# Reordering the last three pairs' schedule across all engines, with the two normalised-token buffers swapped and an extra activation-table preload

A Trainium2 kernel in raw Bass, reviewed for correctness before it was run.

## The reference

~~~python
import numpy as np
import jax
import jax.numpy as jnp
def _softmax(x, axis=-1):
    return jax.nn.softmax(x, axis=axis)
def _gelu(x):
    return jax.nn.gelu(x, approximate=True)
def _silu(x):
    return jax.nn.silu(x)
def _sigmoid(x):
    return jax.nn.sigmoid(x)
def _layernorm(x, axis=-1, eps=1e-05):
    m = jnp.mean(x, axis=axis, keepdims=True)
    v = jnp.var(x, axis=axis, keepdims=True)
    return (x - m) / jnp.sqrt(v + eps)
def _scatter_add(tgt, idx, src, axis=0):
    return tgt.at[idx].add(src)
def _segment_sum(src, seg, n):
    return jax.ops.segment_sum(src, seg, n)
kernel_name = 'mk_vit_tower_cls_d1_tok_img768_r4_34ed23'
def setup_inputs(seed: int=0):
    np.random.seed(seed)
    _w = jnp.asarray
    def _rec_inputs():
        import jax
        import jax.numpy as jnp
        _rk = jax.random.key(seed)
        x = -0.00016672 + 0.999947 * jax.random.normal(jax.random.fold_in(_rk, 1), (16, 128, 128, 3), jnp.float32)
        cls_tok = 0.02 * jax.random.normal(jax.random.fold_in(_rk, 5), (1, 1, 192), jnp.float32)
        return (x, cls_tok)
    x, cls_tok = _rec_inputs()
    def _L0_tok_setup():
        import jax, jax.numpy as jnp
        import numpy as np
        PATCH = 16
        D_MODEL = 192
        def _patchify(imgs, p):
            B, H, Wd, C = imgs.shape
            nh, nw = (H // p, Wd // p)
            x = imgs.reshape(B, nh, p, nw, p, C)
            x = x.transpose(0, 1, 3, 2, 4, 5)
            return x.reshape(B, nh * nw, p * p * C)
        key = jax.random.key(seed)
        k1, k2 = jax.random.split(key)
        B, H, W_, C = (64, 96, 96, 3)
        imgs = jax.random.normal(k1, (B, H, W_, C), dtype=jnp.float32)
        patch_dim = PATCH * PATCH * C
        W = jax.random.normal(k2, (patch_dim, D_MODEL), dtype=jnp.float32) * (1.0 / np.sqrt(patch_dim))
        b = jnp.zeros((D_MODEL,), dtype=jnp.float32)
        return {'imgs': imgs, 'W': W, 'b': b}
    _L0_tok_all = _L0_tok_setup()
    _L0_tok_in = {k: v for k, v in _L0_tok_all.items() if k in ('W', 'b')}
    del _L0_tok_all
    def _L0_attn_setup():
        import jax, jax.numpy as jnp
        import numpy as np
        D_IN = 192
        N_HEADS = 12
        HEAD_DIM = 192 // N_HEADS
        B, S = (4, 512)
        key = jax.random.key(seed)
        ks = jax.random.split(key, 10)
        sc = 0.02
        x = jax.random.normal(ks[0], (B, S, D_IN), dtype=jnp.float32)
        Wq = jax.random.normal(ks[1], (N_HEADS, D_IN, HEAD_DIM), dtype=jnp.float32) * sc
        Wk = jax.random.normal(ks[2], (N_HEADS, D_IN, HEAD_DIM), dtype=jnp.float32) * sc
        Wv = jax.random.normal(ks[3], (N_HEADS, D_IN, HEAD_DIM), dtype=jnp.float32) * sc
        bq = jax.random.normal(ks[4], (N_HEADS, HEAD_DIM), dtype=jnp.float32) * sc
        bk = jax.random.normal(ks[5], (N_HEADS, HEAD_DIM), dtype=jnp.float32) * sc
        bv = jax.random.normal(ks[6], (N_HEADS, HEAD_DIM), dtype=jnp.float32) * sc
        Wo = jax.random.normal(ks[7], (N_HEADS * HEAD_DIM, N_HEADS * HEAD_DIM), dtype=jnp.float32) * sc
        bo = jax.random.normal(ks[8], (N_HEADS * HEAD_DIM,), dtype=jnp.float32) * sc
        return {'x': x, 'Wq': Wq, 'Wk': Wk, 'Wv': Wv, 'bq': bq, 'bk': bk, 'bv': bv, 'Wo': Wo, 'bo': bo}
    _L0_attn_all = _L0_attn_setup()
    _L0_attn_in = {k: v for k, v in _L0_attn_all.items() if k in ('Wq', 'Wk', 'Wv', 'bq', 'bk', 'bv', 'Wo', 'bo')}
    del _L0_attn_all
    def _L0_ffn_setup():
        import jax, jax.numpy as jnp
        import numpy as np
        EPS = 1e-06
        def l2_normalize(x, axis):
            norm = jnp.sqrt(jnp.square(x).sum(axis=axis, keepdims=True))
            return x * (1.0 / (norm + EPS))
        key = jax.random.key(seed)
        ks = jax.random.split(key, 8)
        b, m, d = (32, 256, 192)
        n, p = (8, 4)
        h = d // 8
        X = jax.random.normal(ks[0], (b, m, d), dtype=jnp.float32)
        std_slot = float(np.sqrt(2.0 / (d + n * p)))
        slot_params = jax.random.normal(ks[1], (d, n, p), dtype=jnp.float32) * std_slot
        scale = jnp.ones((), dtype=jnp.float32)
        W_down = jax.random.normal(ks[2], (n, d, h), dtype=jnp.float32) * float(np.sqrt(1.0 / d))
        b_down = jnp.zeros((n, h), dtype=jnp.float32)
        W_up = jax.random.normal(ks[3], (n, h, d), dtype=jnp.float32) * float(np.sqrt(1.0 / h))
        b_up = jnp.zeros((n, d), dtype=jnp.float32)
        return {'X': X, 'slot_params': slot_params, 'scale': scale, 'W_down': W_down, 'b_down': b_down, 'W_up': W_up, 'b_up': b_up}
    _L0_ffn_all = _L0_ffn_setup()
    _L0_ffn_in = {k: v for k, v in _L0_ffn_all.items() if k in ('slot_params', 'scale', 'W_down', 'b_down', 'W_up', 'b_up')}
    del _L0_ffn_all
    return {'x': x, 'cls_tok': cls_tok, 'L0_tok_W': _L0_tok_in['W'], 'L0_tok_b': _L0_tok_in['b'], 'L0_attn_Wq': _L0_attn_in['Wq'], 'L0_attn_Wk': _L0_attn_in['Wk'], 'L0_attn_Wv': _L0_attn_in['Wv'], 'L0_attn_bq': _L0_attn_in['bq'], 'L0_attn_bk': _L0_attn_in['bk'], 'L0_attn_bv': _L0_attn_in['bv'], 'L0_attn_Wo': _L0_attn_in['Wo'], 'L0_attn_bo': _L0_attn_in['bo'], 'L0_ffn_slot_params': _L0_ffn_in['slot_params'], 'L0_ffn_scale': _L0_ffn_in['scale'], 'L0_ffn_W_down': _L0_ffn_in['W_down'], 'L0_ffn_b_down': _L0_ffn_in['b_down'], 'L0_ffn_W_up': _L0_ffn_in['W_up'], 'L0_ffn_b_up': _L0_ffn_in['b_up']}
def reference(x, cls_tok, L0_tok_W, L0_tok_b, L0_attn_Wq, L0_attn_Wk, L0_attn_Wv, L0_attn_bq, L0_attn_bk, L0_attn_bv, L0_attn_Wo, L0_attn_bo, L0_ffn_slot_params, L0_ffn_scale, L0_ffn_W_down, L0_ffn_b_down, L0_ffn_W_up, L0_ffn_b_up):
    import jax
    import jax.numpy as jnp
    def _L0_tok_ref(imgs, W, b):
        import jax, jax.numpy as jnp
        import numpy as np
        PATCH = 16
        D_MODEL = 192
        def _patchify(imgs, p):
            B, H, Wd, C = imgs.shape
            nh, nw = (H // p, Wd // p)
            x = imgs.reshape(B, nh, p, nw, p, C)
            x = x.transpose(0, 1, 3, 2, 4, 5)
            return x.reshape(B, nh * nw, p * p * C)
        x = _patchify(imgs, PATCH)
        return jnp.einsum('bnd,de->bne', x, W) + b
    def _L0_attn_ref(x, Wq, Wk, Wv, bq, bk, bv, Wo, bo):
        import jax, jax.numpy as jnp
        import numpy as np
        D_IN = 192
        N_HEADS = 12
        HEAD_DIM = 192 // N_HEADS
        B, S = (4, 512)
        b, n, _ = x.shape
        q = jnp.einsum('bnd,hdk->bhnk', x, Wq) + bq[None, :, None, :]
        k = jnp.einsum('bnd,hdk->bhnk', x, Wk) + bk[None, :, None, :]
        v = jnp.einsum('bnd,hdk->bhnk', x, Wv) + bv[None, :, None, :]
        scores = jnp.einsum('bhqk,bhsk->bhqs', q, k)
        causal = jnp.tril(jnp.ones((n, n), dtype=bool))
        scores = jnp.where(causal[None, None, :, :], scores, -jnp.inf)
        scale = 1.0 / jnp.sqrt(jnp.asarray(HEAD_DIM, dtype=scores.dtype))
        weights = jax.nn.softmax(scores * scale, axis=-1)
        ctx = jnp.einsum('bhqs,bhsk->bhqk', weights, v)
        ctx = ctx.transpose(0, 2, 1, 3).reshape(b, n, N_HEADS * HEAD_DIM)
        return ctx @ Wo + bo
    def _L0_ffn_ref(X, slot_params, scale, W_down, b_down, W_up, b_up):
        import jax, jax.numpy as jnp
        import numpy as np
        EPS = 1e-06
        def l2_normalize(x, axis):
            norm = jnp.sqrt(jnp.square(x).sum(axis=axis, keepdims=True))
            return x * (1.0 / (norm + EPS))
        b, m, d = X.shape
        _, n, p = slot_params.shape
        Xn = l2_normalize(X, axis=-1)
        sp = l2_normalize(slot_params, axis=1) * scale
        logits = jnp.einsum('bmd,dnp->bmnp', Xn, sp)
        D = jax.nn.softmax(logits, axis=1)
        C = jax.nn.softmax(logits.reshape(b, m, n * p), axis=2).reshape(b, m, n, p)
        X_tilde = jnp.einsum('bmd,bmnp->bnpd', Xn, D)
        H = jax.nn.gelu(jnp.einsum('bnpd,ndh->bnph', X_tilde, W_down) + b_down[None, :, None, :], approximate=False)
        Y_tilde = jnp.einsum('bnph,nhd->bnpd', H, W_up) + b_up[None, :, None, :]
        Y = jnp.einsum('bnpd,bmnp->bmd', Y_tilde, C)
        return Y
    h = _L0_tok_ref(x, L0_tok_W, L0_tok_b)
    h = jnp.concatenate([jnp.broadcast_to(cls_tok, (h.shape[0], 1, h.shape[2])), h], axis=1)
    h = h + _L0_attn_ref(_layernorm(h, axis=-1), L0_attn_Wq, L0_attn_Wk, L0_attn_Wv, L0_attn_bq, L0_attn_bk, L0_attn_bv, L0_attn_Wo, L0_attn_bo)
    h = h + _L0_ffn_ref(_layernorm(h, axis=-1), L0_ffn_slot_params, L0_ffn_scale, L0_ffn_W_down, L0_ffn_b_down, L0_ffn_W_up, L0_ffn_b_up)
    return h
_drawn_inputs = setup_inputs
def setup_inputs(seed=0):
    import zlib
    import numpy as np
    out = dict(_drawn_inputs(seed))
    spreads = {'L0_tok_b': (0.0, 0.1), 'L0_ffn_b_down': (0.0, 0.419), 'L0_ffn_b_up': (0.0, 0.1)}
    factors = {'cls_tok': 4.011,
     'L0_attn_Wq': 8.0,
     'L0_attn_Wk': 8.0,
     'L0_attn_bq': 62.227,
     'L0_attn_bk': 64.0,
     'L0_attn_bv': 8.0,
     'L0_attn_bo': 2.668,
     'L0_ffn_slot_params': 8.0,
     'L0_ffn_W_down': 8.0,
     'L0_ffn_W_up': 2.984}
    for name, (base, spread) in spreads.items():
        noise = np.random.default_rng([zlib.crc32(name.encode()), seed]).standard_normal(out[name].shape)
        drawn = base * np.exp(spread * noise) if base else spread * noise
        out[name] = jnp.asarray(drawn.astype(out[name].dtype))
    for name, factor in factors.items():
        out[name] = (out[name] * factor).astype(out[name].dtype)
    return out
~~~

## The kernel before

This version passed the check below.

Parts that the change does not touch are left out, as marked.

~~~python
from contextlib import ExitStack
import concourse.bass as bass
from concourse import mybir
F32 = mybir.dt.float32
BF16 = mybir.dt.bfloat16
ALU = mybir.AluOpType
ACT = mybir.ActivationFunctionType
AX = mybir.AxisListType
B, NPATCH, D, PIX = 16, 64, 192, 768
HEADS, HD = 12, 16
TOK = NPATCH + 1
EXPERTS, SLOTS, HID = 8, 4, 24
NS = EXPERTS * SLOTS
PAIRS = B // 2
KC = 2
DC = D // KC
PC = PIX // 128
HC = HEADS // KC
HP = HEADS // 2
HPC = HP // KC
VW = 2 * HD + 2
QW = 32
NG = EXPERTS // 4
GROUPS = B // 4
EARLY_IMAGES = B - 4
ACT_HEADS = 3
SM_SCALE = HD ** -0.5
LN_EPS = 1e-5
L2_EPS = 1e-6
MASKED = -1e30
FIELDS_A = [("cls", D), ("btok", D), ("bq", KC), ("bk", KC), ("scale", 1)]
FIELDS_B = [("wq", KC * D), ("wk", KC * D), ("wv", KC * D)]
FIELDS_D = [("bo", D), ("bv", D)]
FIELDS_C = [("wo", KC * D), ("slots", KC * NS), ("wdown", KC * EXPERTS * QW), ("wup", NG * D), ("bdown", NG), ("bup", D)]
# ... lines 35 to 42 left out
def vit_tower_kernel(nc, xt, wtok, pack_a, pack_b, pack_d, pack_c, out_tok, out_cls):
    with ExitStack() as ctx:
        def sb(name, shape, dt=F32):
            return ctx.enter_context(nc.sbuf_tensor(name, shape, dt))
        def sem(name):
            return ctx.enter_context(nc.semaphore(name))
# ... lines 49 to 104 left out
        ln2_s = sb("ln2_s", [128, 7])
        xn = sb("xn", [128, D])
        xn_last = sb("xn_last", [128, D])
        xn_t = sb("xn_t", [DC, KC, 129])
        c_max = sb("c_max", [128, 1])
# ... lines 110 to 127 left out
        c_rstd = sb("c_rstd", [64, 2])
        cls_ln = sb("cls_ln", [64, D])
        cls_ln_t = sb("cls_ln_t", [DC, KC, 64])
        cls_v = sb("cls_v", [64, D])
        cls_v_heads = sb("cls_v_heads", [HEADS, HP, VW])
        cls_v_t = sb("cls_v_t", [DC, KC, 64])
        cls_h = sb("cls_h", [64, D])
        c2_bn = sb("c2_bn", [64, 6])
        c2_mv = sb("c2_mv", [64, 2])
        c2_s = sb("c2_s", [64, 7])
        cls_xn = sb("cls_xn", [64, D])
        cls_xn_t = sb("cls_xn_t", [DC, KC, 64])
        cc_max = sb("cc_max", [64, 1])
        cc_exp = sb("cc_exp", [64, NS])
        cc_sum = sb("cc_sum", [64, 1])
        cc_inv = sb("cc_inv", [64, 1])
        cc = sb("cc", [64, 4, NS])
        cls_comb_t = sb("cls_comb_t", [128, GROUPS, B])
        cls_out = sb("cls_out", [B, D])
        idle = sb("idle", [128, 2 * 128], BF16)
        table = sb("table", [128, 3])
        bank = [ctx.enter_context(nc.psum_tensor(f"bank{i}", [128, 512], F32)) for i in (4, 5, 6, 7)]
        s_ps = ctx.enter_context(nc.psum_tensor("s_ps", [128, KC, 512], F32))
        pt_ps = ctx.enter_context(nc.psum_tensor("pt_ps", [128, 2, 512], F32))
        qx_ps, kl_ps, vm_ps, o_ps = bank
        cls_ps = pt_ps[:, 0, :]
        cls_end_ps = s_ps[:, 1, :]
        tok_first_ps, tok_second_ps = vm_ps, s_ps[:, 0, :]
        hid_ps = s_ps[:, 0, :]
        ys_bank = [s_ps[:, 1, :], pt_ps[:, 0, :], pt_ps[:, 1, :], vm_ps]
        y_bank = [o_ps, pt_ps[:, 0, :], pt_ps[:, 1, :]]
        yc_ps = s_ps[:, 1, :]
        last_context_ps, last_norm2_ps = pt_ps[:, 0, :], pt_ps[:, 1, :]
        in_next, in_a, in_b, in_c, in_d = (sem(n) for n in ("in_next", "in_a", "in_b", "in_c", "in_d"))
        in_first, in_wt = [sem("in_first_0"), sem("in_first_1")], [sem("in_wt_0"), sem("in_wt_1")]
        const_a, hidden_zero, slot_step, cls_step = (sem(n) for n in ("const_a", "hidden_zero", "slot_step", "cls_step"))
        idle_ready, cls_values, cls_bo, cls_xn_col, slot_inv_ready = (sem(n) for n in (
            "idle_ready", "cls_values", "cls_bo", "cls_xn_col", "slot_inv_ready"))
        (tok_done, ln1t_done, qk_done, v_done, s_done, pta_done, ptb_done, pv_done, ot_done, wo_done, xnt_done,
         ll_done, dc_done, xx_done) = (sem(n) for n in (
             "tok_done", "ln1t_done", "qk_done", "v_done", "s_done", "pta_done", "ptb_done", "pv_done", "ot_done",
             "wo_done", "xnt_done", "ll_done", "dc_done", "xx_done"))
        (h_ready, hbo_ready, ln1_step, ln1t_ready, q_ready, k_ready, km_act_ready, km_dve_ready, v_ready, smax_ready, ssub_ready,
         probs_ready, pta_ready, ptb_ready, pinv_ready, ctx_ready, ctxt_ready, h1_ready, ln2_step, xnt_ready,
         cmax_ready, cexp_ready, cinv_ready, comb_ready, dmax_ready, dexp_ready, dinv_ready, disp_ready,
         dcls_ready, dispt_ready, combt_ready, slots_ready) = (sem(n) for n in (
             "h_ready", "hbo_ready", "ln1_step", "ln1t_ready", "q_ready", "k_ready", "km_act_ready", "km_dve_ready",
             "v_ready",
             "smax_ready", "ssub_ready", "probs_ready", "pta_ready", "ptb_ready", "pinv_ready", "ctx_ready",
             "ctxt_ready", "h1_ready", "ln2_step", "xnt_ready", "cmax_ready", "cexp_ready", "cinv_ready",
             "comb_ready", "dmax_ready", "dexp_ready", "dinv_ready", "disp_ready", "dcls_ready", "dispt_ready",
             "combt_ready", "slots_ready"))
        passed = sem("passed")
        hid_done, hid_ready, ys_done, ys_ready, y_done, y_ready, yc_done, yc_ready, out_sp, out_act = (sem(n) for n in (
            "hid_done", "hid_ready", "ys_done", "ys_ready", "y_done", "y_ready", "yc_done", "yc_ready",
            "out_sp", "out_act"))
        SLOT_STEPS = 10
        WAIT_INPUTS, WAIT_NORM1, WAIT_COPY, WAIT_NORM2, WAIT_ROUTING = (
            15, 8, 6, 13, 20)
        IDENT, POWERS, HEAD_MASK, CAUSAL, CLS_HEADS, SLOT_MASK, CONSTANTS = 2, 5, 8, 12, 15, 18, 23
        LN1_STEPS, LN2_STEPS = 5, 7
        names = ("stats mean var_eps rstd ln ln_turned ln_t v_ps v v_heads v_turned v_t wo_ps h".split()
                 + [f"norm2_{i}" for i in range(1, LN2_STEPS)]
                 + "xn xn_turned xn_t logits max exp inv comb comb_turned comb_t".split())
        CLS = {name: i + 1 for i, name in enumerate(names)}
        def has(eng, s, n):
            if not isinstance(n, int) or n > 0:
                eng.wait_ge(s, n)
        def settled(eng):
            eng.sem_inc(passed, 1)
        def capped(n):
            return min(n, PAIRS) if isinstance(n, int) else n
        def all_slots(eng, run):
            run(1)
            with eng.Fori(2, PAIRS - 2) as t:
                run(t)
        EARLY_CHUNKS = 4
        PC_PARTS = [slice(0, PC // 2), slice(PC // 2, PC)]
        block = ctx.enter_context(nc.Block())
# ... lines 207 to 223 left out
        def _(pool):
# ... lines 225 to 261 left out
            def residual(p):
                pool.wait_ge(h_ready, p + 1)
                pool.tensor_tensor(h_all[:, p, :], h_tok[:, :], b_o, ALU.add).then_inc(hbo_ready, 1)
            def norm2_powers(p):
                power(ln2_s[:, 2:4], ln2_s[:, 0:2], powers[:, 1:3], ln2_step, LN2_STEPS * p + 3)
            def cls_share(p):
                pool.wait_ge(disp_ready, p + 1)
                has(pool, xx_done, p)
                settled(pool)
                pool.tensor_scalar(disp_cls[:, :], ident[0:64, 0:64], disp[:, 128:129], None,
                                   ALU.mult).then_inc(dcls_ready, 1)
            def slot(t):
                norm2_powers(t - 1)
                norm1_power(t + 2)
                residual(t + 2)
                cls_share(t - 1)
            norm1_power(0)
            power(c_rstd[:, 1:2], c_rstd[:, 0:1], powers[0:64, 0:1], cls_step, CLS["var_eps"])
            pool.wait_ge(in_d, 16)
            residual(0)
            norm1_power(1)
            residual(1)
            late_masks()
            power(slot_ss[:, :, :], slot_ss[:, :, :], halves[:, :, :], slot_step, 6)
            power(c2_s[:, 2:4], c2_s[:, 0:2], powers[0:64, 1:3], cls_step, CLS["norm2_3"])
            norm1_power(2)
            residual(2)
            all_slots(pool, slot)
            norm2_powers(PAIRS - 3)
            cls_share(PAIRS - 3)
            norm2_powers(PAIRS - 2)
            norm2_powers(PAIRS - 1)
            cls_share(PAIRS - 2)
            cls_share(PAIRS - 1)
        @block.tensor
        def _(pe):
            mm, tr = pe.matmul, pe.transpose
            def two_transposes(dst, src, rows):
                for kc in range(KC):
                    last = tr(dst[0:DC, kc * rows:(kc + 1) * rows], src[0:rows, kc * DC:(kc + 1) * DC],
                              ident[0:rows, 0:rows])
                return last
            def two_chunks(dst, lhs, rhs, first=True):
                for kc in range(KC):
                    last = mm(dst, lhs(kc), rhs(kc), start=first and kc == 0, stop=kc == KC - 1)
                return last
            def keep_clock(n, bank):
                for _ in range(n):
                    mm(bank[:, 0:2 * 128], idle[:, 0:128], idle[:, :], start=True, stop=True)
            def cls_part(result):
                if result == "ln_turned":
# ... lines 313 to 326 left out
                if result == "xn_turned":
                    pe.wait_ge(cls_step, CLS["xn"])
                    pe.wait_ge(q_ready, 2)
                    two_transposes(qx_ps, cls_xn, 64).then_inc(cls_step, 1)
                if result == "logits":
                    two_chunks(cls_end_ps[0:64, 0:NS], lambda k: cls_xn_t[:, k, :], lambda k: slot_dirs[:, k, 0, :])\
                        .then_inc(cls_step, 1)
# ... lines 334 to 337 left out
            def queries_and_keys(p, early):
# ... lines 339 to 342 left out
                for m in range(KC):
                    q_rhs = lambda k: ln1_t[:, k, :, 1:TOK]
                    k_rhs = lambda k: ln1_t[:, k, :, :]
                    two_chunks(qx_ps[0:DC, m * 128:(m + 1) * 128], lambda k: w_q[:, k, m * DC:(m + 1) * DC], q_rhs)
                    last = two_chunks(kl_ps[0:DC, m * 2 * TOK:(m + 1) * 2 * TOK],
                                      lambda k: w_k[:, k, m * DC:(m + 1) * DC], k_rhs)
                last.then_inc(qk_done, 1)
            def embedding(p, bank, first=False, chunks=range(PC)):
                if chunks.start == 0:
                    if not first:
                        pe.wait_ge(in_next, 16 * p)
                    has(pe, slots_ready, p - 3)
                    has(pe, v_ready, p - 1)
                x = xt_first if first else xt_next
                for c in chunks:
# ... lines 358 to 394 left out
            def context(p, early):
                pe.wait_ge(ptb_ready, p + 1)
                if early:
                    has(pe, h1_ready, p)
                    pe.wait_ge(v_ready, p + 1)
                if early and p == 0:
                    pe.wait_ge(cls_values, 1)
# ... lines 402 to 416 left out
            def projection(p, early):
# ... lines 418 to 420 left out
                two_chunks(o_ps[:, 0:D], lambda k: ctx_t[:, k, :], lambda k: w_o[:, k, :]).then_inc(wo_done, 1)
            def turn_norm2(p, tokens, bank):
                pe.wait_ge(ln2_step, LN2_STEPS * (p + 1))
                has(pe, q_ready, capped(p + 3))
                two_transposes(bank, tokens, 128).then_inc(xnt_done, 1)
            def logits(p, early):
                pe.wait_ge(xnt_ready, p + 1)
                if early:
# ... lines 429 to 435 left out
                two_chunks(kl_ps[0:64, 64:64 + 129],
                           lambda k: slot_dirs[:, k, :, :].rearrange("p b s -> p (b s)"),
                           lambda k: xn_t[:, k, :], first=False).then_inc(ll_done, 1)
            def turn_weights(p):
                pe.wait_ge(disp_ready, p + 1)
                settled(pe)
                tr(qx_ps[:, 128:256], comb[:, :, :, :].rearrange("p c b s -> p (c b s)"), ident[:, :])
                tr(qx_ps[:, 0:64], disp[:, 0:128], ident[0:64, 0:64]).then_inc(dc_done, 1)
            def slot_inputs(p, tokens):
                pe.wait_ge(dispt_ready, p + 1)
                pe.wait_ge(dcls_ready, p + 1)
                has(pe, v_ready, capped(p + 3))
                for kc in range(KC):
                    mm(vm_ps[0:DC, kc * 64:(kc + 1) * 64], tokens[:, kc * DC:(kc + 1) * DC], disp_t[:, :],
                       start=True, stop=False)
                    last = mm(vm_ps[0:DC, kc * 64:(kc + 1) * 64], cls_xn[:, kc * DC:(kc + 1) * DC],
                              disp_cls[:, :], start=False, stop=True)
                last.then_inc(xx_done, 1)
            def slot(t):
                early = isinstance(t, int)
# ... lines 456 to 458 left out
                embedding(t + 2, vm_ps)
                turn_norm2(t - 1, xn, qx_ps)
                turn_probs(t)
                logits(t - 1, early)
                context(t, early)
                values(t + 1)
                scores(t + 1, 0, early)
                turn_weights(t - 1)
                turn_context(t, kl_ps)
                turn_norm1(t + 2)
                scores(t + 1, 1, early)
                slot_inputs(t - 1, xn)
                projection(t, early)
            def hidden_units(images):
                for n in range(EXPERTS):
                    g, j = divmod(n, 4)
# ... lines 475 to 501 left out
            pe.wait_ge(idle_ready, 1)
            keep_clock(WAIT_INPUTS, vm_ps)
            embedding(0, tok_first_ps, True)
            embedding(1, tok_second_ps)
            keep_clock(WAIT_NORM1, qx_ps)
            pe.wait_ge(const_a, IDENT)
            turn_norm1(0)
            cls_part("ln_turned")
            keep_clock(WAIT_COPY, qx_ps)
            pe.wait_ge(cls_step, CLS["ln_t"])
            pe.wait_ge(in_b, 16)
# ... lines 513 to 523 left out
            embedding(2, vm_ps, chunks=range(0, EARLY_CHUNKS))
            pe.wait_ge(cls_bo, 1)
            turn_probs(0)
            embedding(2, vm_ps, chunks=range(EARLY_CHUNKS, PC))
            context(0, True)
            values(1)
            scores(1, 0, True)
            turn_context(0, kl_ps)
            cls_part("xn_turned")
            turn_norm1(2)
            scores(1, 1, True)
            projection(0, True)
            all_slots(pe, slot)
            queries_and_keys(PAIRS - 1, True)
            turn_probs(PAIRS - 2)
            pe.wait_ge(slots_ready, PAIRS - 3)
            pe.wait_ge(v_ready, PAIRS - 1)
            keep_clock(WAIT_COPY, vm_ps)
            turn_norm2(PAIRS - 3, xn, qx_ps)
            context(PAIRS - 2, True)
            logits(PAIRS - 3, True)
            values(PAIRS - 1)
            scores(PAIRS - 1, 0, True)
            scores(PAIRS - 1, 1, True)
            turn_context(PAIRS - 2, last_context_ps)
            turn_weights(PAIRS - 3)
            projection(PAIRS - 2, True)
            slot_inputs(PAIRS - 3, xn)
            pe.wait_ge(ssub_ready, KC * PAIRS)
            cls_part("logits")
            turn_probs(PAIRS - 1)
            pe.wait_ge(v_ready, PAIRS)
            pe.wait_ge(slots_ready, EARLY_IMAGES // 2)
            hidden_units(range(0, EARLY_IMAGES))
            context(PAIRS - 1, True)
            turn_norm2(PAIRS - 2, xn, qx_ps)
            turn_context(PAIRS - 1, last_context_ps)
            logits(PAIRS - 2, True)
            cls_part("comb_turned")
            projection(PAIRS - 1, True)
            keep_clock(WAIT_ROUTING, vm_ps)
            turn_weights(PAIRS - 2)
            turn_norm2(PAIRS - 1, xn_last, last_norm2_ps)
            pe.wait_ge(cls_step, CLS["comb_t"])
            pe.wait_ge(hid_ready, EXPERTS)
            slot_outputs(0)
            logits(PAIRS - 1, True)
            slot_inputs(PAIRS - 2, xn)
            slot_outputs(1)
            slot_outputs(2)
            turn_weights(PAIRS - 1)
            token_outputs(0)
            token_outputs(1)
            pe.wait_ge(slots_ready, PAIRS - 1)
            slot_inputs(PAIRS - 1, xn_last)
            token_outputs(2)
            cls_outputs(0)
            pe.wait_ge(slots_ready, PAIRS)
            hidden_units(range(EARLY_IMAGES, B))
            for p in range(3, EARLY_IMAGES // 2):
                token_outputs(p)
            cls_outputs(1)
            slot_outputs(GROUPS - 1)
            cls_outputs(2)
            token_outputs(PAIRS - 2)
            token_outputs(PAIRS - 1)
            cls_outputs(GROUPS - 1)
        @block.vector
        def _(dve):
            dve.memset(table[:, :], 0.0)
            dve.memset(idle[:, :], 0.0).then_inc(idle_ready, 1)
            dve.memset(v_pairs[:, :, :, :], 0.0).then_inc(slot_step, 1)
            dve.memset(comb[:, :, :, :], 0.0).then_inc(slot_step, 1)
            dve.memset(hidden[:, :, :, :, :], 0.0).then_inc(hidden_zero, 1)
            dve.wait_ge(slot_step, 2)
# ... lines 599 to 648 left out
            def cls_largest_logit():
                dve.wait_ge(cls_step, CLS["logits"])
                dve.tensor_reduce(cc_max[:, :], cls_end_ps[0:64, 0:NS], AX.X, ALU.max, negate=True)\
                   .then_inc(cls_step, 1)
# ... lines 653 to 669 left out
            def slot_directions():
# ... lines 671 to 683 left out
                            slot_inv[:, k, :].unsqueeze(1).to_broadcast([DC, EXPERTS, SLOTS]), ALU.mult)
                last.then_inc(slot_step, 1)
            def largest_scores(p):
                src = s_ps[:, :, 0:HC * TOK].rearrange("p m (h j) -> p m h j", j=TOK)
                for m in range(KC):
                    dve.wait_ge(s_done, KC * p + m + 1)
                    dve.tensor_reduce(s_max[:, m * HC:(m + 1) * HC], src[:, m], AX.X, ALU.max).then_inc(smax_ready, 1)
                for m in range(KC):
                    dve.wait_ge(smax_ready, KC * p + m + 1)
                    has(dve, probs_ready, KC * (p - 1) + m + 1)
                    dve.tensor_tensor(
                        s_sub[:, m * HC:(m + 1) * HC, :], src[:, m],
                        s_max[:, m * HC:(m + 1) * HC].unsqueeze(2).to_broadcast([128, HC, TOK]), ALU.subtract)\
                       .then_inc(ssub_ready, 1)
            def residual_and_variance(p):
                dve.wait_ge(wo_done, p + 1)
                dve.wait_ge(hbo_ready, p + 1)
                dve.tensor_tensor(h_all[:, p, :], o_ps[:, 0:D], h_all[:, p, :], ALU.add).then_inc(h1_ready, 1)
                dve.wait_ge(h1_ready, p + 1)
                norm2_variance(ln2_bn, ln2_mv, ln2_s, h_all[:, p, :], ln2_step, LN2_STEPS * p)
            def norm2(p, tokens):
                if tokens is xn:
                    has(dve, xx_done, p)
                norm2_scaled(ln2_mv, ln2_s, h_all[:, p, :], tokens[:, :], ln2_step, LN2_STEPS * p)
            def spread_keys(p, early):
                dve.wait_ge(k_ready, p + 1)
                has(dve, s_done, KC * p)
                if early and p == 0:
                    dve.wait_ge(const_a, HEAD_MASK)
                for h in range(ACT_HEADS, HC):
                    last = dve.tensor_scalar(k_heads[:, :, :, h, :],
                                             k_t[:, :, :].rearrange("d m (b j) -> d m b j", j=TOK),
                                             head_mask[:, h:h + 1], None, ALU.mult)
                last.then_inc(km_dve_ready, 1)
            def norm1_statistics(p, bank):
                dve.wait_ge(tok_done, p + 1)
                has(dve, hbo_ready, p)
                has(dve, ln1_step, LN1_STEPS * p)
                dve.tensor_tensor(h_tok[:, :], bank[:, 0:D], b_tok, ALU.add).then_inc(h_ready, 1)
                dve.wait_ge(h_ready, p + 1)
                dve.bn_stats(ln1_bn[:, :], h_tok[:, :]).then_inc(ln1_step, 1)
                dve.wait_ge(ln1_step, LN1_STEPS * p + 1)
                settled(dve)
# ... lines 727 to 753 left out
            def routing_weights(p):
# ... lines 755 to 762 left out
                    rows = slice(64 * b, 64 * b + 64)
                    last = dve.tensor_scalar(comb[rows, :, b, :], c_exp[rows].unsqueeze(1).to_broadcast([64, 2, NS]),
                                             c_inv[rows, 0:1], None, ALU.mult)
                last.then_inc(comb_ready, 1)
                dve.wait_ge(dinv_ready, p + 1)
                dve.tensor_scalar(disp[:, :], d_exp[:, :], d_inv[:, 0:1], None, ALU.mult).then_inc(disp_ready, 1)
            def spread_values(p):
                dve.wait_ge(v_done, p + 1)
                has(dve, pv_done, p)
                for b in range(2):
                    rows = slice(64 * b, 64 * b + 64)
                    for e in range(2):
                        head = lambda x: x[rows].rearrange("p (i e d) -> p e i d", e=2, d=HD)[:, e]
                        last = dve.tensor_tensor(v_pairs[64 * e:64 * e + 64, b, :, HD * e:HD * e + HD],
                                                 head(vm_ps[:, 0:D]), head(b_v), ALU.add)
                last.then_inc(v_ready, 1)
            def slot(t):
                early = isinstance(t, int)
                largest_scores(t)
                residual_and_variance(t - 1)
                norm2(t - 1, xn)
                if early and t == 1:
                    slot_directions()
                spread_keys(t + 1, early)
                norm1_statistics(t + 2, vm_ps)
                largest_logits(t - 1)
                norm1(t + 2)
                routing_weights(t - 1)
                normalise_context(t)
                spread_values(t + 1)
            def slot_biases(c):
                dve.wait_ge(ys_done, c + 1)
                dve.tensor_tensor(y_slots[:, c, :], ys_bank[c][:, 0:D], b_up, ALU.add).then_inc(ys_ready, 1)
            def token_residual(p):
                dve.wait_ge(y_done, p + 1)
                dve.tensor_tensor(h_all[:, p, :], y_bank[p % 3][:, 0:D], h_all[:, p, :], ALU.add).then_inc(y_ready, 1)
            dve.wait_ge(in_a, 16)
            norm1_statistics(0, tok_first_ps)
            cls_statistics()
            norm1(0)
            cls_norm()
            norm1_statistics(1, tok_second_ps)
            norm1(1)
            cls_value()
            spread_keys(0, True)
            spread_values(0)
            slot_squares()
            largest_scores(0)
            cls_output()
            spread_keys(1, True)
            norm1_statistics(2, vm_ps)
            normalise_context(0)
            cls_norm2()
            norm1(2)
            spread_values(1)
            all_slots(dve, slot)
            largest_scores(PAIRS - 2)
            residual_and_variance(PAIRS - 3)
            norm2(PAIRS - 3, xn)
            spread_keys(PAIRS - 1, False)
            normalise_context(PAIRS - 2)
            largest_logits(PAIRS - 3)
            spread_values(PAIRS - 1)
            routing_weights(PAIRS - 3)
            largest_scores(PAIRS - 1)
            residual_and_variance(PAIRS - 2)
            norm2(PAIRS - 2, xn)
            cls_largest_logit()
            normalise_context(PAIRS - 1)
            cls_weights()
            largest_logits(PAIRS - 2)
            residual_and_variance(PAIRS - 1)
            routing_weights(PAIRS - 2)
            cls_rows()
            norm2(PAIRS - 1, xn_last)
            slot_biases(0)
            largest_logits(PAIRS - 1)
            routing_weights(PAIRS - 1)
            slot_biases(1)
            slot_biases(2)
            dve.wait_ge(dc_done, PAIRS)
            dve.wait_ge(xx_done, PAIRS - 1)
            dve.tensor_copy(disp_t[:, :], qx_ps[:, 0:64]).then_inc(dispt_ready, 1)
            for p in range(EARLY_IMAGES // 2):
                token_residual(p)
            slot_biases(GROUPS - 1)
            for p in range(EARLY_IMAGES // 2, PAIRS):
                token_residual(p)
            dve.wait_ge(yc_done, 1)
            dve.tensor_tensor(cls_out[:, :], yc_ps[0:B, 0:D], cls_h[0:B, :], ALU.add).then_inc(yc_ready, 1)
        @block.scalar
        def _(act):
            for i, part in enumerate(PC_PARTS):
                act.dma_start(xt_first[:, part, :], xt[0, :, part, :]).then_inc(in_first[i], 16)
            act.dma_start(xt_next[:, :, :], xt[1]).then_inc(in_next, 16)
            act.dma_start(pd[:, :], pack_d).then_inc(in_d, 16)
            def load_table(function, into):
                act.wait_ge(idle_ready, 1)
                act.activation(table[:, into:into + 1], table[:, 0:1], function)
            def halves_of(ps, n):
                return ps[0:DC, 0:2 * n].rearrange("p (k r) -> p k r", k=KC)
            def exponentials(p):
                has(act, ptb_done, p)
                for m in range(KC):
                    heads = slice(m * HC, (m + 1) * HC)
                    act.wait_ge(ssub_ready, KC * p + m + 1)
                    last = act.activation(probs[:, heads, :], s_sub[:, heads, 1:TOK], ACT.Exp, scale=SM_SCALE)
                    if m == KC - 1:
                        last = act.activation(probs_cls[:, :], s_sub[:, :, 0], ACT.Exp, scale=SM_SCALE)
                    last.then_inc(probs_ready, 1)
            def queries(p):
                act.wait_ge(qk_done, p + 1)
                has(act, s_done, KC * p)
                for m in range(KC):
                    last = act.activation(q_t[:, m, :], qx_ps[0:DC, m * 128:(m + 1) * 128], ACT.Identity,
                                          bias=b_q[0:DC, m:m + 1])
                last.then_inc(q_ready, 1)
# ... lines 880 to 885 left out
            def spread_keys(p, early):
# ... lines 887 to 893 left out
                last.then_inc(km_act_ready, 1)
            def turned_norm2(p, bank):
                act.wait_ge(xnt_done, p + 1)
                has(act, ll_done, p)
                act.activation(xn_t[:, :, 0:128], halves_of(bank, 128), ACT.Copy).then_inc(xnt_ready, 1)
            def turned_probs(p):
                act.wait_ge(pta_done, p + 1)
                has(act, pv_done, p)
# ... lines 902 to 906 left out
            def routing(p):
                act.wait_ge(cmax_ready, p + 1)
                act.wait_ge(dmax_ready, p + 1)
                has(act, comb_ready, p)
                act.activation(c_exp[:, :], kl_ps[:, 0:NS], ACT.Exp, bias=c_max[:, 0:1],
                               accum_out=c_sum[:, 0:1]).then_inc(cexp_ready, 1)
                has(act, disp_ready, p)
                act.activation(d_exp[:, :], kl_ps[0:64, 64:64 + 129], ACT.Exp, bias=d_max[:, 0:1],
                               accum_out=d_sum[:, 0:1]).then_inc(dexp_ready, 1)
            def turned_weights(p):
                act.wait_ge(dc_done, p + 1)
                has(act, xx_done, p)
                if isinstance(p, int) and p == PAIRS - 1:
                    act.wait_ge(dispt_ready, PAIRS)
                else:
                    act.activation(disp_t[:, :], qx_ps[:, 0:64], ACT.Copy).then_inc(dispt_ready, 1)
                act.activation(comb_t[:, p, :], qx_ps[:, 128:256], ACT.Copy).then_inc(combt_ready, 1)
            def turned_context(p, bank):
                act.wait_ge(ot_done, p + 1)
                has(act, wo_done, p)
                act.activation(ctx_t[:, :, :], halves_of(bank, 128), ACT.Copy).then_inc(ctxt_ready, 1)
            def turned_norm1(p):
# ... lines 929 to 934 left out
                last.then_inc(ln1t_ready, 1)
            def slot_inputs(p):
                act.wait_ge(xx_done, p + 1)
                act.activation(slots_t[:, :, bass.ds(2 * p, 2), :].rearrange("d k b s -> d k (b s)"),
                               halves_of(vm_ps, 64), ACT.Copy).then_inc(slots_ready, 1)
            def slot(t):
                exponentials(t)
                queries(t + 1)
                keys(t + 1)
                spread_keys(t + 1, False)
                turned_norm2(t - 1, qx_ps)
                turned_probs(t)
                routing(t - 1)
                turned_weights(t - 1)
                turned_context(t, kl_ps)
                turned_norm1(t + 2)
                slot_inputs(t - 1)
            def hidden_units(images):
                for n in range(EXPERTS):
                    g, j = divmod(n, 4)
                    rows = slice(32 * j, 32 * j + 32)
                    at = g * 64 + images.start * SLOTS
                    act.activation(hidden[rows, g, images.start:images.stop, n, :],
                                   hid_ps[rows, at:at + len(images) * SLOTS].rearrange("p (b s) -> p b s", s=SLOTS),
                                   ACT.Gelu, bias=b_down[rows, g:g + 1]).then_inc(hid_ready, 1)
            turned_norm1(0)
            act.wait_ge(cls_step, CLS["ln_turned"])
            act.activation(ln1_t[:, :, :, 0], halves_of(cls_ps, 64)[:, :, 0:2], ACT.Copy)
            act.activation(cls_ln_t[:, :, :], halves_of(cls_ps, 64), ACT.Copy).then_inc(cls_step, 1)
            queries(0)
            keys(0)
            turned_norm1(1)
            spread_keys(0, True)
            act.wait_ge(cls_step, CLS["v_turned"])
            act.activation(cls_v_t[:, :, :], halves_of(cls_ps, 64), ACT.Copy).then_inc(cls_step, 1)
            queries(1)
            keys(1)
            exponentials(0)
            turned_probs(0)
            spread_keys(1, True)
            turned_context(0, kl_ps)
            act.wait_ge(cls_step, CLS["xn_turned"])
            act.activation(cls_xn_t[:, :, :], halves_of(qx_ps, 64), ACT.Copy).then_inc(cls_step, 1)
            act.activation(xn_t[:, :, 128:129], halves_of(qx_ps, 64)[:, :, 0:1], ACT.Copy).then_inc(cls_xn_col, 1)
            turned_norm1(2)
            all_slots(act, slot)
            exponentials(PAIRS - 2)
            turned_probs(PAIRS - 2)
            queries(PAIRS - 1)
            keys(PAIRS - 1)
            turned_norm2(PAIRS - 3, qx_ps)
            spread_keys(PAIRS - 1, False)
            routing(PAIRS - 3)
            turned_context(PAIRS - 2, last_context_ps)
            turned_weights(PAIRS - 3)
            slot_inputs(PAIRS - 3)
            exponentials(PAIRS - 1)
            turned_probs(PAIRS - 1)
            turned_norm2(PAIRS - 2, qx_ps)
            act.wait_ge(cls_step, CLS["max"])
            act.activation(cc_exp[:, :], cls_end_ps[0:64, 0:NS], ACT.Exp, bias=cc_max[:, 0:1],
                           accum_out=cc_sum[:, 0:1]).then_inc(cls_step, 1)
            turned_context(PAIRS - 1, last_context_ps)
            routing(PAIRS - 2)
            act.wait_ge(hid_done, 1)
            act.wait_ge(hidden_zero, 1)
            hidden_units(range(0, EARLY_IMAGES))
            turned_norm2(PAIRS - 1, last_norm2_ps)
            turned_weights(PAIRS - 2)
            load_table(ACT.Exp, 1)
            routing(PAIRS - 1)
            slot_inputs(PAIRS - 2)
            load_table(ACT.Gelu, 2)
            turned_weights(PAIRS - 1)
            slot_inputs(PAIRS - 1)
            act.wait_ge(hid_done, 2)
            hidden_units(range(EARLY_IMAGES, B))
            act.wait_ge(y_ready, PAIRS - 1)
            act.dma_start(out_tok[:, PAIRS - 2, :], h_all[:, PAIRS - 2, :]).then_inc(out_act, 16)
            act.wait_ge(out_act, 16)
def _packed(np, fields, arrays, rows):
    got = np.zeros((rows, width(fields)), np.float32)
    at = 0
    for name, n in fields:
        a = arrays[name]
        got[:a.shape[0], at:at + n] = a.reshape(a.shape[0], n)
        at += n
    return got
def kernel(**inputs):
    import numpy as np
    import concourse.bacc as bacc
    from concourse.bass_utils import run_bass_kernel_spmd
    a = {k.removeprefix("L0_"): np.asarray(v) for k, v in inputs.items()}
# ... lines 1028 to 1056 left out
    for name, v in (("xt", x), ("wtok", wt), ("pack_a", pack_a), ("pack_b", pack_b), ("pack_d", pack_d), ("pack_c", pack_c)):
        arrays[name] = np.ascontiguousarray(v)
        args.append(nc.dram_tensor(name, arrays[name].shape, F32, kind="ExternalInput").ap())
    args.append(nc.dram_tensor("out_tok", (128, PAIRS, D), F32, kind="ExternalOutput").ap())
    args.append(nc.dram_tensor("out_cls", (B, D), F32, kind="ExternalOutput").ap())
# ... lines 1062 to 1068 left out
~~~

## The change

The change shortens the drain after the steady loop. Pair 7's scores and exponentials no longer queue behind pair 5's routing, and the first batch of expert hidden units moves behind pair 7's projection. Pair 6's normalised tokens go to `xn_last` and are transposed in `last_norm2_ps`, so they need not wait for pair 5 to release `xn`; pair 7 then reuses `xn` once `xx_done` shows it free. A Gelu table load is issued ahead of the first hidden units, and an unused wait constant is dropped.

~~~diff
--- before.py
+++ after.py
@@ -144,9 +144,9 @@
         cc = sb("cc", [64, 4, NS])
         cls_comb_t = sb("cls_comb_t", [128, GROUPS, B])
         cls_out = sb("cls_out", [B, D])
         idle = sb("idle", [128, 2 * 128], BF16)
-        table = sb("table", [128, 3])
+        table = sb("table", [128, 4])
         bank = [ctx.enter_context(nc.psum_tensor(f"bank{i}", [128, 512], F32)) for i in (4, 5, 6, 7)]
         s_ps = ctx.enter_context(nc.psum_tensor("s_ps", [128, KC, 512], F32))
         pt_ps = ctx.enter_context(nc.psum_tensor("pt_ps", [128, 2, 512], F32))
         qx_ps, kl_ps, vm_ps, o_ps = bank
@@ -181,10 +181,10 @@
         hid_done, hid_ready, ys_done, ys_ready, y_done, y_ready, yc_done, yc_ready, out_sp, out_act = (sem(n) for n in (
             "hid_done", "hid_ready", "ys_done", "ys_ready", "y_done", "y_ready", "yc_done", "yc_ready",
             "out_sp", "out_act"))
         SLOT_STEPS = 10
-        WAIT_INPUTS, WAIT_NORM1, WAIT_COPY, WAIT_NORM2, WAIT_ROUTING = (
-            15, 8, 6, 13, 20)
+        WAIT_INPUTS, WAIT_NORM1, WAIT_COPY, WAIT_ROUTING = (
+            15, 8, 6, 20)
         IDENT, POWERS, HEAD_MASK, CAUSAL, CLS_HEADS, SLOT_MASK, CONSTANTS = 2, 5, 8, 12, 15, 18, 23
         LN1_STEPS, LN2_STEPS = 5, 7
         names = ("stats mean var_eps rstd ln ln_turned ln_t v_ps v v_heads v_turned v_t wo_ps h".split()
                  + [f"norm2_{i}" for i in range(1, LN2_STEPS)]
@@ -287,10 +287,10 @@
             norm1_power(2)
             residual(2)
             all_slots(pool, slot)
             norm2_powers(PAIRS - 3)
+            norm2_powers(PAIRS - 2)
             cls_share(PAIRS - 3)
-            norm2_powers(PAIRS - 2)
             norm2_powers(PAIRS - 1)
             cls_share(PAIRS - 2)
             cls_share(PAIRS - 1)
         @block.tensor
@@ -540,43 +540,42 @@
             pe.wait_ge(v_ready, PAIRS - 1)
             keep_clock(WAIT_COPY, vm_ps)
             turn_norm2(PAIRS - 3, xn, qx_ps)
             context(PAIRS - 2, True)
-            logits(PAIRS - 3, True)
             values(PAIRS - 1)
             scores(PAIRS - 1, 0, True)
             scores(PAIRS - 1, 1, True)
             turn_context(PAIRS - 2, last_context_ps)
-            turn_weights(PAIRS - 3)
+            logits(PAIRS - 3, True)
             projection(PAIRS - 2, True)
-            slot_inputs(PAIRS - 3, xn)
             pe.wait_ge(ssub_ready, KC * PAIRS)
             cls_part("logits")
             turn_probs(PAIRS - 1)
-            pe.wait_ge(v_ready, PAIRS)
-            pe.wait_ge(slots_ready, EARLY_IMAGES // 2)
-            hidden_units(range(0, EARLY_IMAGES))
+            turn_weights(PAIRS - 3)
             context(PAIRS - 1, True)
-            turn_norm2(PAIRS - 2, xn, qx_ps)
+            turn_norm2(PAIRS - 2, xn_last, last_norm2_ps)
+            slot_inputs(PAIRS - 3, xn)
             turn_context(PAIRS - 1, last_context_ps)
             logits(PAIRS - 2, True)
             cls_part("comb_turned")
             projection(PAIRS - 1, True)
+            pe.wait_ge(slots_ready, EARLY_IMAGES // 2)
+            hidden_units(range(0, EARLY_IMAGES))
             keep_clock(WAIT_ROUTING, vm_ps)
             turn_weights(PAIRS - 2)
-            turn_norm2(PAIRS - 1, xn_last, last_norm2_ps)
+            turn_norm2(PAIRS - 1, xn, last_norm2_ps)
             pe.wait_ge(cls_step, CLS["comb_t"])
             pe.wait_ge(hid_ready, EXPERTS)
             slot_outputs(0)
             logits(PAIRS - 1, True)
-            slot_inputs(PAIRS - 2, xn)
+            slot_inputs(PAIRS - 2, xn_last)
             slot_outputs(1)
             slot_outputs(2)
             turn_weights(PAIRS - 1)
             token_outputs(0)
             token_outputs(1)
             pe.wait_ge(slots_ready, PAIRS - 1)
-            slot_inputs(PAIRS - 1, xn_last)
+            slot_inputs(PAIRS - 1, xn)
             token_outputs(2)
             cls_outputs(0)
             pe.wait_ge(slots_ready, PAIRS)
             hidden_units(range(EARLY_IMAGES, B))
@@ -700,11 +699,10 @@
                 dve.wait_ge(hbo_ready, p + 1)
                 dve.tensor_tensor(h_all[:, p, :], o_ps[:, 0:D], h_all[:, p, :], ALU.add).then_inc(h1_ready, 1)
                 dve.wait_ge(h1_ready, p + 1)
                 norm2_variance(ln2_bn, ln2_mv, ln2_s, h_all[:, p, :], ln2_step, LN2_STEPS * p)
-            def norm2(p, tokens):
-                if tokens is xn:
-                    has(dve, xx_done, p)
+            def norm2(p, tokens, used):
+                has(dve, xx_done, used)
                 norm2_scaled(ln2_mv, ln2_s, h_all[:, p, :], tokens[:, :], ln2_step, LN2_STEPS * p)
             def spread_keys(p, early):
                 dve.wait_ge(k_ready, p + 1)
                 has(dve, s_done, KC * p)
@@ -779,9 +777,9 @@
             def slot(t):
                 early = isinstance(t, int)
                 largest_scores(t)
                 residual_and_variance(t - 1)
-                norm2(t - 1, xn)
+                norm2(t - 1, xn, t - 1)
                 if early and t == 1:
                     slot_directions()
                 spread_keys(t + 1, early)
                 norm1_statistics(t + 2, vm_ps)
@@ -817,25 +815,25 @@
             spread_values(1)
             all_slots(dve, slot)
             largest_scores(PAIRS - 2)
             residual_and_variance(PAIRS - 3)
-            norm2(PAIRS - 3, xn)
+            norm2(PAIRS - 3, xn, PAIRS - 3)
             spread_keys(PAIRS - 1, False)
             normalise_context(PAIRS - 2)
+            spread_values(PAIRS - 1)
+            largest_scores(PAIRS - 1)
             largest_logits(PAIRS - 3)
-            spread_values(PAIRS - 1)
+            residual_and_variance(PAIRS - 2)
             routing_weights(PAIRS - 3)
-            largest_scores(PAIRS - 1)
-            residual_and_variance(PAIRS - 2)
-            norm2(PAIRS - 2, xn)
+            norm2(PAIRS - 2, xn_last, 0)
             cls_largest_logit()
             normalise_context(PAIRS - 1)
             cls_weights()
             largest_logits(PAIRS - 2)
             residual_and_variance(PAIRS - 1)
             routing_weights(PAIRS - 2)
             cls_rows()
-            norm2(PAIRS - 1, xn_last)
+            norm2(PAIRS - 1, xn, PAIRS - 2)
             slot_biases(0)
             largest_logits(PAIRS - 1)
             routing_weights(PAIRS - 1)
             slot_biases(1)
@@ -978,34 +976,35 @@
             act.activation(xn_t[:, :, 128:129], halves_of(qx_ps, 64)[:, :, 0:1], ACT.Copy).then_inc(cls_xn_col, 1)
             turned_norm1(2)
             all_slots(act, slot)
             exponentials(PAIRS - 2)
+            queries(PAIRS - 1)
             turned_probs(PAIRS - 2)
-            queries(PAIRS - 1)
             keys(PAIRS - 1)
             turned_norm2(PAIRS - 3, qx_ps)
             spread_keys(PAIRS - 1, False)
+            turned_context(PAIRS - 2, last_context_ps)
+            exponentials(PAIRS - 1)
             routing(PAIRS - 3)
-            turned_context(PAIRS - 2, last_context_ps)
+            turned_probs(PAIRS - 1)
             turned_weights(PAIRS - 3)
+            turned_norm2(PAIRS - 2, last_norm2_ps)
             slot_inputs(PAIRS - 3)
-            exponentials(PAIRS - 1)
-            turned_probs(PAIRS - 1)
-            turned_norm2(PAIRS - 2, qx_ps)
             act.wait_ge(cls_step, CLS["max"])
             act.activation(cc_exp[:, :], cls_end_ps[0:64, 0:NS], ACT.Exp, bias=cc_max[:, 0:1],
                            accum_out=cc_sum[:, 0:1]).then_inc(cls_step, 1)
             turned_context(PAIRS - 1, last_context_ps)
             routing(PAIRS - 2)
+            load_table(ACT.Gelu, 1)
             act.wait_ge(hid_done, 1)
             act.wait_ge(hidden_zero, 1)
             hidden_units(range(0, EARLY_IMAGES))
             turned_norm2(PAIRS - 1, last_norm2_ps)
             turned_weights(PAIRS - 2)
-            load_table(ACT.Exp, 1)
+            load_table(ACT.Exp, 2)
             routing(PAIRS - 1)
             slot_inputs(PAIRS - 2)
-            load_table(ACT.Gelu, 2)
+            load_table(ACT.Gelu, 3)
             turned_weights(PAIRS - 1)
             slot_inputs(PAIRS - 1)
             act.wait_ge(hid_done, 2)
             hidden_units(range(EARLY_IMAGES, B))
~~~

## The check

The check is the build for the chip, then a run in the instruction-level simulator with its race detector on. The run must end, and the outputs must be finite and agree with the reference within bounds. The ways it can end:

A. it passes
B. a data race: two accesses to the same memory (SBUF, PSUM or DRAM) that nothing orders, a PSUM bank conflict among them
C. a semaphore race: a wait that different increments can meet, or an increment or clear that is not ordered with a wait and can change what the wait sees
D. deadlock or hang: instructions wait on each other for ever, whether the build finds the cycle, the simulator stops, or the run times out
E. NaN or inf turns up in an output or on the way
F. wrong values: finite, but they differ from the reference by more than the check allows
G. a read of memory that was never written or still holds another tile's data, or an access out of bounds
H. the build refuses the kernel: no space, an operand or instruction that the hardware rules do not allow, or a check of the builder such as low-precision accumulation
I. the chip stops the program with an error

## The review, before the run

PAIRS = 8, so the loop ends with slot 5 and the tail handles pairs 5, 6 and 7.

**Token buffers (highest risk).**
- `xn` holds pair 5. Its readers are `turn_norm2(5)` and `slot_inputs(5, xn)`, the latter raising `xx_done` to 6. The next writer is `norm2(PAIRS - 1, xn, PAIRS - 2)`, which waits for `xx_done` >= 6. This is exact.
- `xn_last` is written once, by `norm2(PAIRS - 2, xn_last, 0)`; 0 means no wait and nothing reads it earlier. Both PE readers of pair 6 and both of pair 7 name the swapped buffer.
- Inside the loop `norm2(t - 1, xn, t - 1)` gives the old threshold.

**PSUM banks.**
- `pt_ps[:, 1]`: `turn_norm2(6)` now writes it after `turn_probs(7)`. `context(7)` comes between and waits `ptb_ready` >= 8, so ACT has read the probabilities. `turn_norm2(7)` rewrites it after `logits(6)` waited `xnt_ready` >= 7.
- `pt_ps[:, 0]`: context 6 is read before `projection(6)`, which precedes `turn_probs(7)`.
- `qx_ps`: `turn_weights(5)` follows `logits(5)`, which waited `xnt_ready` 6. `turn_weights(6)` needs both ACT copies of pair 5. They precede `turned_norm2(6)` in ACT order, and `logits(6)` waited on its increment.
- `kl_ps`: `routing(5)` precedes `turned_norm2(6)` on ACT, so `logits(6)` is ordered behind it. `routing(6)` is covered by `disp_ready` 7.
- `vm_ps`: `slot_inputs(5)` waits `v_ready` 8. `keep_clock(WAIT_ROUTING, vm_ps)` still follows the `slots_ready` >= 6 wait, which moved with `hidden_units`.
- `s_ps`: CLS logits and hidden units both follow `ssub_ready` >= 16.
- `o_ps`: `context(7)` waits `h1_ready` 7.

**Cycles, walked engine by engine.**
- `largest_scores(7)` now runs before `largest_logits(5)`. It needs `s_done` 15 and 16, which PE issues before `logits(5)`.
- ACT's `exponentials(7)` needs `ssub_ready` 15 and 16, and `ptb_done` 7 from PE's earlier `turn_probs(6)`. `routing(5)` then needs `logits(5)`, which PE issues before `turn_probs(7)`.
- `turn_weights(5)` needs `disp_ready` 6, from DVE after residual 6. That needs `projection(6)`, already issued.
- `turn_norm2(6)` needs `ln2_step` 49, hence `norm2_powers(6)`. Pool now issues it before `cls_share(5)`, and it waits only for DVE's residual 6. `cls_share(5)` then serves `slot_inputs(5)`.
- ACT runs `turned_weights(5)`, `turned_norm2(6)`, `slot_inputs(5)`. PE issues the matching `turn_weights(5)`, `turn_norm2(6)`, `slot_inputs(5)` in that order.
- `cls_weights` waits for ACT's class exponent, which needs `slot_inputs(5)` and the class maximum; neither needs later DVE work.
- `hidden_units` on ACT sits after `routing(6)`. That needs `logits(6)`, which PE issues before its own `hidden_units`.
- `queries(7)` before `turned_probs(6)` matches the loop's ACT order.

**Side effects of the Pool swap.** `norm2_powers(6)` no longer proves that `cls_share(5)` has read `disp`. The proof now runs `dcls_ready` 6, `slot_inputs(5)`, `logits(6)`, `ll_done` 7, `routing_weights(6)`. `disp_cls` stays guarded by `has(pool, xx_done, p)`.

**Semaphores.** No increment is added or removed. `ln2_step` stays 7 per pair, alternating DVE and Pool. The single DVE increment of `dispt_ready` still follows `xx_done` 7. The `cls_step` chain keeps its order.

**SBUF reuse.**
- `s_sub` column 0 is read by the class exponential, which raises `probs_ready` to 14. `turn_probs(6)` precedes `scores(7, ·)`, so `largest_scores(7)` cannot overtake that read.
- `xn_t` waits `ll_done` 6, `ctx_t` waits `wo_done` 7, and `v_pairs` waits `pv_done` 7.

**Shapes and numerics.** `table` has four columns and the loads write 1, 2 and 3. The arithmetic is unchanged.

**Least trust.** The omitted lines are the weakest place. A wait in `turn_context` on routing of the previous pair would now close a cycle, because `logits(5)` follows `turn_context(6)`. The loop does not need such a wait, since `turn_weights(t - 1)` precedes `turn_context(t)` there. A hidden use of `WAIT_NORM2` would break the build; no visible line uses it.

A 86%, B 5%, C 1%, D 4%, E 0.5%, F 1%, G 0.5%, H 1.5%, I 0.5%.

Forecast: A.

## The result

The version passed the check.

## An earlier try

An earlier version of this change failed with a data race:

~~~text
PsumBankConflict: PSUM bank conflict (core 0): PE WRITE(bank4) and the earlier Activation READ(bank4) both use PSUM bank 0, partitions 0-31, and nothing orders them: the earlier instruction is Activation instruction #171 and engine PE is only synchronized with Activation instructions through #169. Two engines may not access one 2048-byte PSUM bank within the same 32-partition quadrant at the same time, reads included and whether or not their bytes overlap (here partitions 0-127 on Activation and 0-95 on PE): the bank is one single-ported RAM per partition and the hardware does not arbitrate. On trn2 the NEFF runs to completion and NRT reports TRAINIUM_NC_ERROR_TYPE_PSUM_COLLISION (NRT_EXEC_COMPLETED_WITH_ERR, code 1004), a colliding read can return corrupted data and a colliding Activation or DVE write is mostly dropped; measured for every pairing of a PE write, an Activation read or write and a DVE read or write in one block, clean across quadrants and across banks. Order the two with a semaphore wait, or put them on different banks. (neuron-cc's scheduler fences such pairs, in a pass concourse does not run; Tile serializes the accesses to each PSUM bank.)
[cut]
~~~

From that version to this one:

~~~diff
--- before.py
+++ after.py
@@ -546,19 +546,19 @@
             scores(PAIRS - 1, 1, True)
             turn_context(PAIRS - 2, last_context_ps)
             logits(PAIRS - 3, True)
             projection(PAIRS - 2, True)
             pe.wait_ge(ssub_ready, KC * PAIRS)
             cls_part("logits")
             turn_probs(PAIRS - 1)
             turn_weights(PAIRS - 3)
             context(PAIRS - 1, True)
-            turn_norm2(PAIRS - 2, xn_last, qx_ps)
+            turn_norm2(PAIRS - 2, xn_last, last_norm2_ps)
             slot_inputs(PAIRS - 3, xn)
             turn_context(PAIRS - 1, last_context_ps)
             logits(PAIRS - 2, True)
             cls_part("comb_turned")
             projection(PAIRS - 1, True)
             pe.wait_ge(slots_ready, EARLY_IMAGES // 2)
             hidden_units(range(0, EARLY_IMAGES))
             keep_clock(WAIT_ROUTING, vm_ps)
             turn_weights(PAIRS - 2)
@@ -981,19 +981,19 @@
             turned_probs(PAIRS - 2)
             keys(PAIRS - 1)
             turned_norm2(PAIRS - 3, qx_ps)
             spread_keys(PAIRS - 1, False)
             turned_context(PAIRS - 2, last_context_ps)
             exponentials(PAIRS - 1)
             routing(PAIRS - 3)
             turned_probs(PAIRS - 1)
             turned_weights(PAIRS - 3)
-            turned_norm2(PAIRS - 2, qx_ps)
+            turned_norm2(PAIRS - 2, last_norm2_ps)
             slot_inputs(PAIRS - 3)
             act.wait_ge(cls_step, CLS["max"])
             act.activation(cc_exp[:, :], cls_end_ps[0:64, 0:NS], ACT.Exp, bias=cc_max[:, 0:1],
                            accum_out=cc_sum[:, 0:1]).then_inc(cls_step, 1)
             turned_context(PAIRS - 1, last_context_ps)
             routing(PAIRS - 2)
             load_table(ACT.Gelu, 1)
             act.wait_ge(hid_done, 1)
             act.wait_ge(hidden_zero, 1)
~~~

## Which parts matter

Each of these was run through the same check:

- the change without its part at lines 148 to 186 (from `table = sb("table", [128, 3])`) of the kernel before: was refused by the build ("IndexError: slice (Some(3), Some(4), None) for dimension 1 is out of range [0, 3] for [128, 3] /   line 1061, in kernel: vit_tower_kernel(nc, *args) /   line 851, in vit_tower_kernel: @block.scalar")
- the change without its part at lines 291 to 551 (from `cls_share(PAIRS - 3)`) of the kernel before: deadlocked ("DeadlockException: Deadlock detected! / simulate(): machine quiescent with 5 timeline(s) still parked — deadlock: /   core 0 I-1272: parked on SemWait { wait: SyncWait { sync_type: semaphore, id: 127, ant_name: Some("wo_done"), wait_mode: sem_ge_imm, wait_value: Some(7), wait_reg: None }, receive_overhead_ns: 11 }")
- the change without its part at lines 555 to 571 (from `pe.wait_ge(v_ready, PAIRS)`) of the kernel before: deadlocked ("DeadlockException: Deadlock detected! / simulate(): machine quiescent with 42 timeline(s) still parked — deadlock: /   core 0 I-1282: parked on SemWait { wait: SyncWait { sync_type: semaphore, id: 125, ant_name: Some("pv_done"), wait_mode: sem_ge_imm, wait_value: Some(8), wait_reg: None }, receive_overhead_ns: 7 }")

## Why

**The transpose target of pair 6 decides the race.** PAIRS is 8, so the tail handles pairs 5, 6 and 7. The earlier try differs only in where `turn_norm2(PAIRS - 2, ...)` writes and `turned_norm2(PAIRS - 2, ...)` reads. It used `qx_ps`, which is bank4, and failed with a PE write against an Activation read of bank4.

In that try PE ran `turn_weights(PAIRS - 3)`, `context(PAIRS - 1, True)`, then the transposes into `qx_ps`. `context` waits `pe.wait_ge(ptb_ready, p + 1)`, which is 8. On ACT, `turned_weights(PAIRS - 3)` comes after `turned_probs(PAIRS - 1)`, so that wait says nothing about its two copies out of `qx_ps`. The report fits. PE knew ACT through #169, and #171 fits the `comb_t` copy, a 128-partition read. The partitions 0-95 of the write are the 96 of `dst[0:DC, ...]`.

The old schedule was safe on `qx_ps`. PE waited `slots_ready` for pair 5 before `turn_norm2(PAIRS - 2, xn, qx_ps)`, and ACT raises that count after both copies. The reorder moved that wait later.

The passing version writes `last_norm2_ps`, which is `pt_ps[:, 1, :]`. The last ACT reads there are those of `turned_probs(PAIRS - 1)`, and the `ptb_ready` wait in `context` covers them. The next write, `turn_norm2(PAIRS - 1, xn, last_norm2_ps)`, follows `logits(PAIRS - 2, True)`, which waited `xnt_ready` 7. The same wait covers the next write of `qx_ps` by `turn_weights(PAIRS - 2)`, because ACT runs `turned_weights(PAIRS - 3)` before `turned_norm2(PAIRS - 2, last_norm2_ps)`.

**The order of PE and DVE decides the deadlock.**
- DVE now runs `residual_and_variance(PAIRS - 2)` before `routing_weights(PAIRS - 3)`. The first waits `wo_done` 7; the second raises `disp_ready` to 6.
- On PE, `turn_weights(PAIRS - 3)` waits `disp_ready` 6, so `projection(PAIRS - 2, True)`, which raises `wo_done` to 7, must come first. It does.
- With the part at lines 291 to 551 left out, PE keeps `turn_weights(PAIRS - 3)` before the projection. PE waits for `disp_ready`, and DVE stands before it waiting for `wo_done`. The run parked on `wo_done` >= 7.

That run also undid the Pool swap, so it does not show whether the swap is needed. By reading, `cls_share(PAIRS - 3)` needs only `disp_ready` 6 and `xx_done` 5, so the old Pool order closes no cycle (not run alone).

**The run without lines 555 to 571** drops pair 5's `turn_weights` and `slot_inputs` from PE, because they were moved into that part. PE then waits for `slots_ready` 6, which cannot arrive, and never reaches `context(PAIRS - 1, True)`. That fits the parked wait on `pv_done` >= 8. The run shows that the parts belong together; it tests no ordering.

**Buffers.** `norm2(PAIRS - 1, xn, PAIRS - 2)` waits `xx_done` 6, which pair 5's `slot_inputs` raises after its last read of `xn`. DVE's earlier `residual_and_variance(PAIRS - 1)` already waits `wo_done` 8, and that projection follows the same reader on PE. The swap is therefore covered twice.

**`vm_ps`.** Pair 5's `slot_inputs` waits `v_ready` 8 through `capped(p + 3)`, as it did before the change, and `context(PAIRS - 1, True)` waits for the same count, so the removed explicit wait was redundant. `keep_clock(WAIT_ROUTING, vm_ps)` stays behind `pe.wait_ge(slots_ready, EARLY_IMAGES // 2)`, which orders it after ACT's copy of pair 5's slot inputs out of that bank.

**`table`.** `load_table(ACT.Gelu, 3)` writes column 3, so four columns are needed; with three the build raised IndexError.

**Not settled:** the bodies of `turn_probs`, `turned_probs`, `turn_context` and `normalise_context` are partly or wholly left out. Whether the schedule is faster is not shown.

## On a chip

A simulator pass does not show that the reordered tail or the added `load_table(ACT.Gelu, 1)` saves time on a chip. The Trainium skill's page "ScalarE: Activation LUTs" puts a switch of table set at about 2.7 µs and says that a compiler pass places the loads, so the gain depends on that placement; no timing is shown.

## The review in hindsight

The forecast was right. The deciding step for the race was "`context(7)` comes between and waits `ptb_ready` >= 8, so ACT has read the probabilities", joined with the line that `turn_weights(6)` is ordered behind pair 5's copies through `xnt_ready`. In the earlier try the next PE write of `qx_ps`, pair 6's transpose, had no such order behind those copies.

The deciding step for the deadlock was "`turn_weights(5)` needs `disp_ready` 6, from DVE after residual 6. That needs `projection(6)`, already issued." The run with lines 291 to 551 left out parks on that dependence.

The ranking was the weak point. The review put the token buffers first as "highest risk", although `residual_and_variance(PAIRS - 1)` waits `wo_done` 8 and so already orders pair 7's write of `xn` behind pair 5's `slot_inputs`. It gave the least trust to the omitted lines, a possible wait in `turn_context` first. The visible choice of bank for pair 6's transpose was the sharper edge: the same schedule fails when the bank argument of `turn_norm2(PAIRS - 2, ...)` and `turned_norm2(PAIRS - 2, ...)` is `qx_ps`.

## What to carry to other kernels

When work is moved past a wait, list every bank that the wait protected as a side effect, and find a new order for each. A wait on one result of an in-order engine says nothing of what that engine issues after that result; the earlier try's PE write was ordered behind Activation #169 and needed #171. When two engines' queues are both reordered, take each wait of one, find the increment on the other, and check that nothing before that increment needs something after the wait. The Trainium skill's page "PSUM — Partial Sum Buffer" asks for this ordering per bank and quadrant, reads included, and not per address.
